# A change to a kernel

A Trainium2 kernel in raw Bass. Each change is traced through the code before it is run; then its result is given, and at the end why.

## The inputs

From the reference program:

~~~python
kernel_name = 'mk_cond_seq_d4_seqx_r8_38a781'
~~~

The reference program's inputs, by name, type and shape:

~~~text
x: float32 [32, 128, 144]
cond_1152: float32 [32, 144]
L0_cond_w_adaln: float32 [144, 864]
L0_cond_b_adaln: float32 [864]
L0_cond_w_qkv: float32 [144, 432]
L0_cond_b_qkv: float32 [432]
L0_cond_w_proj: float32 [144, 144]
L0_cond_b_proj: float32 [144]
L0_cond_w_gate: float32 [144, 4]
L0_cond_w1: float32 [4, 144, 576]
L0_cond_b1: float32 [4, 576]
L0_cond_w2: float32 [4, 576, 144]
L0_cond_b2: float32 [4, 144]
L1_cond_W_qkv: float32 [144, 432]
L1_cond_b_qkv: float32 [432]
L1_cond_W_proj: float32 [144, 144]
L1_cond_b_proj: float32 [144]
L1_cond_W_fc1: float32 [144, 576]
L1_cond_b_fc1: float32 [576]
L1_cond_W_fc2: float32 [576, 144]
L1_cond_b_fc2: float32 [144]
L1_cond_W_ada: float32 [144, 864]
L1_cond_b_ada: float32 [864]
L2_cond_g1: float32 [1]
L2_cond_g2: float32 [1]
L2_cond_qkv_w: float32 [432, 144]
L2_cond_qkv_b: float32 [432]
L2_cond_qg: float32 [1]
L2_cond_kg: float32 [1]
L2_cond_proj_w: float32 [144, 144]
L2_cond_proj_b: float32 [144]
L2_cond_fc1_w: float32 [576, 144]
L2_cond_fc1_b: float32 [576]
L2_cond_fc2_w: float32 [144, 576]
L2_cond_fc2_b: float32 [144]
L2_cond_ada_w: float32 [864, 144]
L2_cond_ada_b: float32 [864]
L3_cond_qkv_w: float32 [144, 432]
L3_cond_qkv_b: float32 [432]
L3_cond_proj_w: float32 [144, 144]
L3_cond_proj_b: float32 [144]
L3_cond_fc1_w: float32 [144, 576]
L3_cond_fc1_b: float32 [576]
L3_cond_fc2_w: float32 [576, 144]
L3_cond_fc2_b: float32 [144]
L3_cond_ada_w: float32 [144, 864]
L3_cond_ada_b: float32 [864]
~~~

## The kernel

This version passes the check below. Parts that the changes do not touch are left out, as marked.

~~~python
import math
from contextlib import ExitStack
import concourse.bass as bass
from concourse import mybir
F32 = mybir.dt.float32
F32R = mybir.dt.float32r
BF16 = mybir.dt.bfloat16
I32 = mybir.dt.int32
ALU = mybir.AluOpType
ACT = mybir.ActivationFunctionType
AX = mybir.AxisListType
B, T, C = 32, 128, 144
H, D = 16, 9
HID = 576
# ... lines 15 to 18 left out
TG = G * T
CM = 128
CR_CH = C - CM
REM = 4 * CR_CH + 2
QK_ROWS = 96
QK_DIMS = QK_ROWS // H
KS = 6 * D
# ... lines 26 to 29 left out
KT = HID // 128 + 1
TAIL = HID - 128 * (KT - 1)
VS = D + 1
# ... lines 33 to 40 left out
def build(nc, io):
    ctx = ExitStack()
    with ctx:
        def sb(name, shape, dt=F32):
            return ctx.enter_context(nc.sbuf_tensor(name, shape, dt))
        def sem(name):
            return ctx.enter_context(nc.semaphore(name))
# ... lines 48 to 76 left out
        hT = sb("hT", [CM, 2, TG])
        hmod = sb("hmod", [REM - 2, TG])
        hhi = sb("hhi", [REM - 2, TG], F32R)
        hr = sb("hr", [REM, 2, TG], F32R)
        parts = sb("parts", [QK_ROWS, 3, 3, TG], BF16)
        res = sb("res", [QK_ROWS, 2, TG])
        qk = sb("qk", [128, 2, 2, 8, TG], BF16)
# ... lines 84 to 91 left out
        OnT = sb("OnT", [CM, TG])
        ohi = sb("ohi", [REM - 2, TG], F32R)
        onr = sb("onr", [REM, TG], F32R)
        gx = sb("gx", [T, 2, 2, C])
        hid = sb("hid", [128, KT, TG])
# ... lines 97 to 110 left out
        vt = wfc1[0:TOK_V[0], L - 1:L + 1, 0:TG]
        vT = hid_f[0:G * D, 0:H * T]
# ... lines 113 to 121 left out
        qk_scr = nc.dram_tensor("qk_scr", [2, 2, 3, D, H, TG], BF16, kind="Internal").ap()
        tok_scr = nc.dram_tensor("tok_scr", [2, 2, G, 3, D, H, T], BF16, kind="Internal").ap()
        v_scr = nc.dram_tensor("v_scr", [2, G, D, H, T], F32, kind="Internal").ap()
        gate_scr = nc.dram_tensor("gate_scr", [L, 2, B, C], F32, kind="Internal").ap()
        q_c, q_x0, q_x1, q_w0 = sem("q_c"), sem("q_x0"), sem("q_x1"), sem("q_w0")
        q_ada = [sem(f"q_ada{l}") for l in range(L)]
        q_w1 = sem("q_w1")
        q_st = [sem(f"q_st{i}") for i in range(NST)]
        q_gs, q_out = sem("q_gs"), sem("q_out")
        q_w, q_r = sem("q_w"), [sem("q_r0"), sem("q_r1")]
        q_vw, q_vr, q_mask = sem("q_vw"), sem("q_vr"), sem("q_mask")
        q_m = [sem("q_m0"), sem("q_m1")]
        q_g = [sem("q_g0"), sem("q_g1")]
        s_ada, s_ht, s_hr, s_qk, s_qt = sem("s_ada"), sem("s_ht"), sem("s_hr"), sem("s_qk"), sem("s_qt")
        s_v, s_sm, s_mt, s_st, s_pv = sem("s_v"), sem("s_sm"), sem("s_mt"), sem("s_st"), sem("s_pv")
        s_ot, s_otok, s_ont, s_onr, s_pj = sem("s_ot"), sem("s_otok"), sem("s_ont"), sem("s_onr"), sem("s_pj")
        s_fc1, s_y, s_lg, s_vt = sem("s_fc1"), sem("s_y"), sem("s_lg"), sem("s_vt")
        a_si, a_gt, a_ht, a_p1, a_qt = sem("a_si"), sem("a_gt"), sem("a_ht"), sem("a_p1"), sem("a_qt")
        a_sq, a_exp, a_v, a_ot, a_ont = sem("a_sq"), sem("a_exp"), sem("a_v"), sem("a_ot"), sem("a_ont")
        a_gelu, a_vt = sem("a_gelu"), sem("a_vt")
        d_set, d_wa, d_ws, d_mod, d_stat = sem("d_set"), sem("d_wa"), sem("d_ws"), sem("d_mod"), sem("d_stat")
        d_mv, d_xn, d_hm, a_ha, d_hr = sem("d_mv"), sem("d_xn"), sem("d_hm"), sem("a_ha"), sem("d_hr")
        d_r1, d_p2, d_sm, d_mt, d_rec = sem("d_r1"), sem("d_p2"), sem("d_sm"), sem("d_mt"), sem("d_rec")
        d_on, a_oa, d_onr, d_gate, d_ss = sem("d_on"), sem("a_oa"), sem("d_onr"), sem("d_gate"), sem("d_ss")
        d_nw, d_qn, d_top, d_cw, d_y = sem("d_nw"), sem("d_qn"), sem("d_top"), sem("d_cw"), sem("d_y")
        d_rep, d_xr, a_ox = sem("d_rep"), sem("d_xr"), sem("a_ox")
        g_zero, g_set, g_ra, g_rb, g_rc = sem("g_zero"), sem("g_set"), sem("g_ra"), sem("g_rb"), sem("g_rc")
        g_rd, g_rs, g_p3, g_x, g_ew = sem("g_rd"), sem("g_rs"), sem("g_p3"), sem("g_x"), sem("g_ew")
        alone = sem("alone")
        block = ctx.enter_context(nc.Block())
        chunks = [("qkv", l) for l in range(1)] + [("proj", 0), ("gate", 0)] + [("fc1", L - 1 + e) for e in range(E)]
        for l in range(1, L):
            chunks += [("qkv", l), ("proj", l), ("fc1", l - 1)]
        NEAR = 2
        WIDTH = {"qkv": 3 * C, "proj": C, "fc1": HID, "gate": E}
        SPLIT = {"qkv": rqkv, "proj": rproj, "fc1": rfc1}
        def written(l, n):
            return 64 * (n + 1) if l < 3 else 64 * 24 + 192 * (n + 1 - 24)
        def read(l, n):
            return 96 * (n + 1) if l < 3 else 96 * 24 + 144 * (n + 1 - 24)
        def fc1_slot(l, e):
            return L - 1 + e if l == 0 else l - 1
        fc1_base = [8 * sum(FC1_OF[:l]) for l in range(L + 1)]
        y_base = [8 * sum(Y_OF[:l]) for l in range(L + 1)]
        @block.sync
        def _(sp):
            def load_chunk(i):
                what, k = chunks[i]
                n = WIDTH[what]
# ... lines 171 to 173 left out
                sp.dma_start(stage[0:4 * CR_CH, i % NST, 0:n], src.unsqueeze(0).to_broadcast([4, CR_CH, n])) \
                    .then_inc(q_st[i % NST], 16)
                if bias is not None:
                    sp.dma_start(stage[4 * CR_CH:REM, i % NST, 0:n], bias.unsqueeze(0).to_broadcast([2, n])) \
# ... lines 178 to 184 left out
            for i, a in enumerate(io.gains):
                sp.dma_start(gains[:, i:i + 1], a.unsqueeze(0).to_broadcast([128, 1])).then_inc(q_c, 16)
# ... lines 187 to 218 left out
            def load_gates(l, w, g, p, n1):
                sp.wait_ge(d_gate, CR + 2 * n1 - 2)
                sp.dma_start(gbuf[:, p, :, :].rearrange("t b c -> t (b c)"),
                             gate_scr[l, w, bass.ds(G * g, G), :].rearrange("b c -> (b c)").unsqueeze(0)
                             .to_broadcast([T, G * C])).then_inc(q_g[p], 16)
            def write_parts(l, n, p):
                for m in range(3):
# ... lines 226 to 228 left out
                    for side in range(2):
                        a = max(0, QK_DIMS * m - D * side)
                        b = min(D, QK_DIMS * (m + 1) - D * side)
                        if a >= b:
                            continue
                        r0 = H * (a + D * side) - QK_ROWS * m
                        src = parts[r0:r0 + H * (b - a), m]
                        if l < 3:
                            sp.dma_start(qk_scr[p, side, :, a:b].rearrange("a d h t -> (d h) a t"), src).then_inc(q_w, 16)
                            continue
                        for part in range(3):
                            sp.dma_start(tok_scr[p, side, :, part, a:b].rearrange("b d h t -> (d h) b t"),
                                         src[:, part].rearrange("r (b t) -> r b t", b=G)).then_inc(q_w, 16)
# ... lines 242 to 246 left out
            def read_parts(l, n, p):
                sp.wait_ge(s_st, CR + 16 * (n - 1))
                sp.wait_ge(q_w, written(l, n))
                for s in range(2):
                    r0 = 64 * s
                    for part in range(3):
                        rows = (3 - part) * D
                        if l < 3:
                            q_src, k_src = (qk_scr[p, side, :, :, 8 * s:8 * s + 8].rearrange("a d h t -> (a d) (h t)")
                                            for side in range(2))
                            dst = qk[r0:r0 + rows, p].rearrange("r s h t -> r s (h t)")
                            sp.dma_start(dst[:, 0], q_src[0:rows]).then_inc(q_r[s], 16)
                            sp.dma_start(dst[:, 1], k_src[D * part:D * part + D].unsqueeze(0)
                                         .to_broadcast([3 - part, D, 8 * TG])).then_inc(q_r[s], 16)
                        else:
                            bs = slice(2 * s, 2 * s + 2)
                            dst = qk[r0:r0 + rows, p].rearrange("r s h t -> r s (h t)") \
                                .rearrange("r s (b x) -> r s b x", b=2)
                            sp.dma_start(dst[:, 0], tok_scr[p, 0].rearrange("b a d h t -> (a d) b (h t)")[0:rows, bs]) \
                                .then_inc(q_r[s], 16)
                            for i in range(3 - part):
                                sp.dma_start(dst[D * i:D * i + D, 1],
                                             tok_scr[p, 1, :, part].rearrange("b d h t -> d b (h t)")[:, bs]) \
                                    .then_inc(q_r[s], 16)
                        r0 += rows
                if l == 3:
                    sp.wait_ge(s_v, CR + 2 * n)
                    sp.sem_inc(alone, 1)
                    sp.wait_ge(q_vw, 32 * (n + 1 - 24))
                    sp.dma_start(vT, v_scr[p].rearrange("b d h t -> (b d) (h t)")).then_inc(q_vr, 16)
            def write_max(l, u, up, b, p):
                if l < 3:
# ... lines 279 to 285 left out
            def attention(l):
# ... lines 287 to 292 left out
                if l == 3:
                    sp.wait_ge(s_st, CR + 16 * n0)
                    for p in range(2):
                        for side in range(2):
                            for r in (KS, 64 + KS):
                                sp.dma_start(qk[r:r + TB, p, side].rearrange("r h t -> r (h t)")
                                             .rearrange("r (x t) -> r x t", t=T),
                                             maskb[:, side, :].unsqueeze(1).to_broadcast([TB, 2 * H, T])) \
                                    .then_inc(q_mask, 16)
# ... lines 302 to 313 stand in the diff
                        if j < 2:
                            write_max(l, u, j % 2, j + 2, p)
                        elif nxt:
# ... lines 317 to 322 stand in the diff
                step(6, 0, False, True)
                step(7, 1, False, False)
            def mlp(l):
                n1 = 16 * l + 8
                load_gates(l, 1, 0, 0, n1)
                def step(g, p):
                    if l == L - 1:
                        sp.wait_ge(g_x, CR + 2 * (n1 + g + 1))
                        sp.dma_start(io.out.rearrange("b t c -> t b c")[:, bass.ds(G * g, G), :],
                                     X[:, bass.ds(G * g, G), :]).then_inc(q_out, 16)
                with sp.Fori(0, 3) as i:
# ... lines 334 to 349 left out
        def _(pe):
# ... lines 351 to 384 left out
            def q_and_k_by_token(l, n, n1, p, where):
                pe.wait_ge(a_ht, CR + 4 * (n1 + 1))
                pe.wait_ge(d_hr, CR + n1 + 1)
                for b, o in where:
                    if o == 2:
                        pe.wait_ge(a_qt, CR + 4 * (n - 16) + b)
                    pe.matmul(bank[o][:, 0:2 * C], hT[:, p, T * b:T * b + T], wqkv[:, l, 0:2 * C],
                              start=True, stop=False)
                    pe.matmul(bank[o][:, 0:2 * C], hr[:, p, T * b:T * b + T], rqkv[:, l, 0:2 * C],
                              start=False, stop=True).then_inc(s_qt, 1)
            def q_and_k(l, n, n1, p, where):
                if l == 2:
                    pe.wait_ge(a_qt, CR + 4 * (n - 16 + 1))
                    pe.wait_ge(d_qn, CR + 8 * (n - 16 + 1))
                    for m, o in where:
                        if o == 2:
                            pe.wait_ge(d_r1, CR + 3 * n + m)
                        for b in range(G):
                            mm = pe.transpose(bank[o][0:QK_ROWS, T * b:T * b + T],
                                              qs[:, b, QK_ROWS * m:QK_ROWS * m + QK_ROWS], ident[:])
                        mm.then_inc(s_qk, 1)
                    return
                pe.wait_ge(a_ht, CR + 4 * (n1 + 1))
                pe.wait_ge(d_hr, CR + n1 + 1)
                for m, o in where:
                    cols = slice(QK_ROWS * m, QK_ROWS * m + QK_ROWS)
                    out = bank[o][0:QK_ROWS, :]
                    if o == 2 and m > 0 and len(where) == 1:
                        pe.wait_ge(d_r1, CR + 3 * n + m)
                    pe.matmul(out, wqkv[:, l, cols], hT[:, p, :], start=True, stop=False)
                    pe.matmul(out, rqkv[:, l, cols], hr[:, p, :], start=False, stop=True).then_inc(s_qk, 1)
# ... lines 416 to 420 left out
            def values(l, p, q):
                if l == 3:
                    for i in range(H // 2):
                        mm = pe.transpose(bank[3 + q][:, G * D * i:G * D * i + G * D],
                                          vT[:, H // 2 * q + i:H * T:H], ident[0:G * D, 0:G * D])
# ... lines 426 to 503 left out
            def attention(l):
# ... lines 505 to 515 left out
                for g in range(2):
# ... lines 517 to 522 left out
                    if l == 2:
                        q_and_k_by_token(l, n0 + g, m0 + g, g, ((0, 0), (1, 1), (2, 3), (3, 4)))
                    q_and_k(l, n0 + g, m0 + g, g, ((0, 0), (1, 1), (2, 2)))
# ... lines 526 to 529 left out
                    elif g == 0:
# ... lines 531 to 536 left out
                    pe.wait_ge(q_vr, 16)
                    values(l, 0, 0)
                    values(l, 0, 1)
                    pe.wait_ge(q_mask, 16 * 8)
                pe.wait_ge(a_v, CR + 2 * (n0 + 1))
                pe.wait_ge(d_hm, CR + 4 * (m0 + 2))
                if l == 2:
                    pe.wait_ge(a_qt, CR + 8)
                for s in range(2):
                    pe.wait_ge(q_r[s], read(l, n0))
                for j in range(3):
                    for c in range(4 if j < 2 else 2):
                        scores_for_max(l, 4 * n0 + j, j, 0, c)
                    if j < 2 and l < 3:
                        turn_max(4 * n0 + j, j)
                pe.wait_ge(d_r1, CR + 3 * (n0 + 2))
                pe.wait_ge(q_m[0], 16 * (2 * n0 + 1))
                for c in range(2):
                    scores(l, 16 * n0 + c, 0, 0, c)
                def step(g, p, f1, nxt):
                    n, n1 = n0 + g, m0 + g
                    weigh.n, weigh.gates = n, 2 * n1
                    for j in range(G):
                        nb = 4 * n + j
                        for c in range(4):
                            K = 4 * nb + c
                            if c < 2 or j < G - 1 or nxt:
                                if c == 2:
                                    pe.wait_ge(q_m[(j + 1) % 2], 16 * (2 * n + (j + 1) // 2 + 1))
                                pe.wait_ge(a_exp, CR + K + 1)
                                b, q = (j, p) if c < 2 else (j + 1, p) if j < G - 1 else (0, 1 - p)
                                scores(l, K + 2, b, q, (c + 2) % 4)
                            weigh(K, nb, j, p, c)
                            if c == 2 and l < 3 and (j < 2 or nxt):
                                if j == 0:
                                    pe.wait_ge(d_gate, CR + 2 * n1)
                                elif j > 1:
                                    pe.wait_ge(d_on, CR + nb - 1)
                                turn_max(nb + 2, j % 2)
                            if nxt and (j, c) in ((1, 2), (2, 0)):
                                pe.wait_ge(q_r[c == 0], read(l, n + 1))
                            ahead, cm = (j + 2, c + 2) if c < 2 else (j + 3, c - 2)
                            if ahead < G:
# ... lines 580 to 605 stand in the diff
                        for q in range(2):
                            if l < 3:
# ... lines 608 to 618 stand in the diff
                            pe.sem_inc(alone, 1)
                        pe.wait_ge(q_vr, 16 * (n - 24 + 2))
                        pe.sem_inc(alone, 1)
                        values(l, 1 - p, 0)
                        values(l, 1 - p, 1)
                    project(l, n)
                    if f1 and l == 2:
# ... lines 626 to 634 stand in the diff
                m0 = 16 * l + 8
                n_last = 8 * (l + 1)
                if l == 0:
                    pe.wait_ge(q_w1, 16 * (2 * (L - 1) + 1 + 4 * (L + E - 1)))
                    pe.wait_ge(d_ws, CR + len(chunks) + 1)
                pe.wait_ge(a_exp, CR + 16 * n_last)
                pe.wait_ge(d_gate, CR + 2 * m0)
                pe.wait_ge(d_onr, CR + n_last)
                def first(e, f0):
                    for m in range(KT):
                        rows = min(128, HID - 128 * m)
                        cols = slice(128 * m, 128 * m + rows)
                        k = fc1_slot(l, e)
                        out = bank[2 + m % 3][0:rows, :]
# ... lines 649 to 655 left out
                def second(e, f0, y0, n1):
                    k = fc1_slot(l, e)
                    for q in range(2):
# ... lines 659 to 662 left out
                        for b in (2 * q, 2 * q + 1):
                            out = bank[5 + q][:, C * (b % 2):C * (b % 2) + C]
                            for t in range(KT):
                                if q == 0 and b == 0:
                                    pe.wait_ge(a_gelu, CR + f0 + t + 1)
                                rows = 128 if t < KT - 1 else TAIL + 1
                                mm = pe.matmul(out, hid[0:rows, t, T * b:T * b + T], wfc2[0:rows, k, t, :],
# ... lines 670 to 677 left out
                def step(g, p, nxt):
                    n1 = m0 + g
                    first.p = p
                    pe.wait_ge(a_ht, CR + 4 * (n1 + 1))
                    pe.wait_ge(d_hr, CR + n1 + 1)
                    if l == 0:
                        pe.wait_ge(d_top, CR + 2 * g)
                        gate_logits(p)
                    for e in range(E if l == 0 else 1):
                        f0 = fc1_base[l] + FC1_OF[l] * g + KT * e
                        first(e, f0)
                        if e == 0 and nxt:
                            t_main(n1 + 1, 1 - p, 0)
                            t_rem(n1 + 1, 1 - p, 1)
                        second(e, f0, y_base[l] + Y_OF[l] * g + 2 * e, n1)
                t_main(m0, 0, 0)
                t_rem(m0, 0, 1)
                with pe.Fori(0, 3) as i:
# ... lines 696 to 707 left out
        def _(act):
# ... lines 709 to 722 left out
            def part1(l, n, q_reuse, tiles=range(3), bank_of=lambda m: m):
                for m in tiles:
                    act.wait_ge(s_qk, CR + 3 * n + m + 1)
                    if m == 0 and q_reuse:
                        act.wait_ge(q_w, written(l, n - 1))
                    act.activation(parts[:, m, 0, :], bank[bank_of(m)][0:QK_ROWS, :], ACT.Copy).then_inc(a_p1, 1)
            def values_t_out(n, q_reuse):
                for m, rows in enumerate(TOK_V):
# ... lines 731 to 733 left out
                    act.activation(vt[0:rows, m, :], bank[3 + m][0:rows, :], ACT.Copy).then_inc(a_vt, 1)
            def head_squares(n, where):
                for b, o in where:
                    r = 4 * (n - 16) + b
                    act.wait_ge(s_qt, CR + r + 1)
                    act.wait_ge(d_ss, CR + r - 1)
                    act.activation(sq[:, b % 2, :], bank[o][:, 0:2 * C], ACT.Square).then_inc(a_sq, 1)
                    act.activation(qs[:, b, :], bank[o][:, 0:2 * C], ACT.Copy).then_inc(a_qt, 1)
            def values_out(l, n, p, q):
                act.wait_ge(s_v, CR + 2 * n + q + 1)
                if l == 3:
                    out = V[:, p, :, VS * H // 2 * q:VS * H // 2 * (q + 1)].rearrange("t b (h e) -> t b h e", e=VS)
                    act.activation(out[:, :, :, 0:D], bank[3 + q][:, 0:2 * C].rearrange("t (h b d) -> t b h d", b=G, d=D),
                                   ACT.Copy).then_inc(a_v, 1)
                    return
                out = V[:, p, 2 * q:2 * q + 2, 0:H * VS].rearrange("t b (h e) -> t b h e", e=VS)[:, :, :, 0:D]
                act.activation(out, bank[3 + q][:, 0:2 * C].rearrange("t (b h d) -> t b h d", b=2, h=H), ACT.Copy) \
                    .then_inc(a_v, 1)
            def attention(l):
                n0, m0 = 8 * l, 16 * l
                scale = 3.0 if l == 2 else float(D) ** -0.5
                for g in range(2):
                    mod_main(l, 0, g, g, m0 + g, 2)
                    round_rem(m0 + g)
                    if l == 2:
                        head_squares(n0 + g, ((0, 0), (1, 1), (2, 3), (3, 4)))
                    part1(l, n0 + g, n0 + g > 0)
# ... lines 761 to 776 left out
                def step(g, p, f1, nxt):
                    n, n1 = n0 + g, m0 + g
                    for j in range(G):
                        nb = 4 * n + j
                        for c in range(4):
                            if c < 2 or j < G - 1 or nxt:
                                weights(4 * nb + c + 2, (c + 2) % 4)
                            if c == 2:
# ... lines 785 to 808 stand in the diff
                    act.activation(Onr[:], On[:, :, CM:C].unsqueeze(2).to_broadcast([T, G, 4, CR_CH]), ACT.Copy) \
                        .then_inc(a_ox, 1)
                    act.wait_ge(s_ont, CR + n + 1)
                    act.activation(OnT[:], bank[7][:], ACT.Copy).then_inc(a_ont, 1)
# ... lines 813 to 828 stand in the diff
                m0 = 16 * l + 8
                func = ACT.Gelu if l == 3 else ACT.Gelu_apprx_tanh
                mod_main(l, 1, 0, 0, m0, 0)
                round_rem(m0)
                if l == 0:
                    act.wait_ge(d_ws, CR + len(chunks) + 1)
                def step(g, p, nxt):
                    for e in range(E if l == 0 else 1):
                        f0 = fc1_base[l] + FC1_OF[l] * g + KT * e
                        y0 = y_base[l] + Y_OF[l] * g + 2 * e
                        for m in range(KT):
                            rows = min(128, HID - 128 * m)
                            act.wait_ge(s_fc1, CR + f0 + m + 1)
                            if m == 0:
                                act.wait_ge(s_y, CR + y0)
                            act.activation(hid[0:rows, m, :], bank[2 + m % 3][0:rows, :], func) \
                                .then_inc(a_gelu, 1)
                        if e == 0 and nxt:
                            mod_main(l, 1, g + 1, 1 - p, m0 + g + 1, 0)
                            round_rem(m0 + g + 1)
                with act.Fori(0, 3) as i:
# ... lines 850 to 866 left out
        def _(dve):
# ... lines 868 to 870 left out
            def split_chunk(i):
                what, k = chunks[i]
                n = WIDTH[what]
                rows = REM - 2 if what == "gate" else REM
                dve.wait_ge(q_st[i % NST], sum((16 if chunks[x][0] == "gate" else 32) for x in range(i % NST, i + 1, NST)))
                st = stage[0:rows, i % NST, 0:n]
                out = rgate[:] if what == "gate" else SPLIT[what][:, k, :]
                dve.wait_ge(d_ws, CR + i)
                dve.tensor_copy(wtmp[0:rows, 0:n], st).then_inc(d_wa, 1)
                dve.wait_ge(d_wa, CR + i + 1)
                dve.scalar_tensor_tensor(out, wtmp[0:rows, 0:n].bitcast(F32), masks[0:rows, 1:2], st,
                                         ALU.mult, ALU.add).then_inc(d_ws, 1)
            def stats(l, which, g, p, n1):
                if not (l == 0 and which == 0):
                    dve.wait_ge(g_x, CR + 2 * (n1 - 7))
                dve.wait_ge(d_mv, CR + 4 * n1)
                for b in range(G):
                    dve.bn_stats(stat[:, b, :], X[:, bass.ds(G * g + b, 1), :].rearrange("t b c -> t (b c)")) \
                        .then_inc(d_stat, 1)
                dve.wait_ge(g_rs, CR + n1 - 1)
                for b in range(G):
                    dve.wait_ge(d_stat, CR + 4 * n1 + b + 1)
                    dve.sem_inc(alone, 1)
                    dve.bn_aggr(mv[:, p, b, :], stat[:, b, :]).then_inc(d_mv, 1)
            def normalise(l, g, p, n1):
                dve.wait_ge(g_rs, CR + n1 + 1)
                dve.wait_ge(s_hr, CR + n1 - 1)
                for b in range(G):
                    x = X[:, bass.ds(G * g + b, 1), :].rearrange("t b c -> t (b c)")
                    if l == 2:
                        dve.tensor_scalar(xn[:, p, b, :], x, rstd[:, p, b:b + 1], None, ALU.mult) \
                            .then_inc(d_xn, 1)
                    else:
                        dve.tensor_scalar(xn[:, p, b, :], x, mv[:, p, b, 0:1], rstd[:, p, b:b + 1],
                                          ALU.subtract, ALU.mult).then_inc(d_xn, 1)
                dve.wait_ge(d_xn, CR + 4 * (n1 + 1))
                dve.tensor_copy(xr[:, p], xn[:, p, :, CM:C].unsqueeze(2).to_broadcast([T, G, 4, CR_CH])) \
                    .then_inc(d_xr, 1)
            def mod_rem(l, which, g, p, n1, o):
                dve.wait_ge(s_hr, CR + n1 + 1)
                dve.wait_ge(d_hr, CR + n1)
                for b in range(G):
                    at = bass.ds(G * g + b, 1)
                    dve.tensor_scalar(hmod[:, T * b:T * b + T], bank[o][0:REM - 2, T * b:T * b + T],
                                      modr[:, l, 2 * which + 1, at], modr[:, l, 2 * which, at], ALU.mult, ALU.add) \
                        .then_inc(d_hm, 1)
# ... lines 917 to 920 left out
            def parts23(l, n, tiles=range(3), bank_of=lambda m: m):
                for m in tiles:
                    i = 3 * n + m
                    dve.wait_ge(a_p1, CR + i + 1)
                    dve.wait_ge(g_p3, CR + (i - 1 if m else i))
                    dve.tensor_tensor(res[:, m % 2, :], bank[bank_of(m)][0:QK_ROWS, :], parts[:, m, 0, :], ALU.subtract) \
                        .then_inc(d_r1, 1)
                    dve.wait_ge(d_r1, CR + i + 1)
                    dve.tensor_copy(parts[:, m, 1, :], res[:, m % 2, :]).then_inc(d_p2, 1)
            def head_sums(n, seqs=range(G)):
                for b in seqs:
                    dve.wait_ge(a_sq, CR + 4 * (n - 16) + b + 1)
                    dve.tensor_reduce(ss[:, b, :].rearrange("t (w h) -> t w h", w=2),
                                      sq[:, b % 2, :].rearrange("t (w d h) -> t w h d", w=2, d=D), AX.X, ALU.add) \
                        .then_inc(d_ss, 1)
            def head_norms(n):
# ... lines 937 to 955 left out
                for b in range(G):
                    for w in range(2):
                        v = qs[:, b, C * w:C * w + C].rearrange("t (d h) -> t d h", d=D)
                        dve.scalar_tensor_tensor(v, v, gains[:, 2 + w:3 + w],
                                                 rs[:, b, H * w:H * w + H].unsqueeze(1).to_broadcast([T, D, H]),
                                                 ALU.mult, ALU.mult).then_inc(d_qn, 1)
            def head_max(l, u, up, c):
# ... lines 963 to 965 left out
                elif c == 0:
# ... lines 967 to 969 left out
            def max_out(u, up):
                dve.wait_ge(s_mt, CR + u + 1)
                if not isinstance(u, int) or u >= 2:
                    dve.wait_ge(q_m[up], max_out.count)
                dve.tensor_copy(mT[:, up, :], bank[7][:].bitcast(BF16)[0:H, 0:T]).then_inc(d_mt, 1)
            def attention(l):
                n0, m0 = 8 * l, 16 * l
                def normed(nb, b):
                    dve.wait_ge(s_otok, CR + nb + 1)
                    o = bank[7][:].rearrange("q (h e) -> q h e", e=32)
                    if b == 0:
                        dve.wait_ge(s_onr, CR + normed.n)
                    dve.reciprocal(rec[:, b % 2, :], o[:, :, D]).then_inc(d_rec, 1)
                    dve.wait_ge(d_rec, CR + nb + 1)
                    dve.tensor_tensor(On[:, b, :].rearrange("q (h d) -> q h d", d=D), o[:, :, 0:D],
                                      rec[:, b % 2, :].unsqueeze(2).to_broadcast([T, H, D]), ALU.mult) \
                        .then_inc(d_on, 1)
# ... lines 987 to 991 left out
                for g in range(2):
                    stats(l, 0, g, g, m0 + g)
                for g in range(2):
                    normalise(l, g, g, m0 + g)
                for g in range(2):
                    mod_rem(l, 0, g, g, m0 + g, 5)
                    split_rem(g, m0 + g)
                    if l == 2:
                        head_sums(n0 + g)
                        head_norms(n0 + g)
# ... lines 1002 to 1007 stand in the diff
                        head_max(l, 4 * n0 + j, j % 2, c)
# ... lines 1009 to 1015 stand in the diff
                    for j in range(G):
# ... lines 1017 to 1068 stand in the diff
                k0 = 16 * g
                cnt = [0]
                def link(ins):
                    cnt[0] += 1
                    ins.then_inc(d_cw, 1)
                    dve.wait_ge(d_cw, CR + k0 + cnt[0])
# ... lines 1075 to 1087 left out
                dve.tensor_tensor(lg[:], lg[:], lmax[:].unsqueeze(2).to_broadcast([T, G, E]), ALU.subtract) \
# ... lines 1089 to 1094 left out
                link(dve.tensor_tensor(cw[:], cw[:], csum[:].unsqueeze(2).to_broadcast([T, G, E]), ALU.mult))
                assert cnt[0] == 16
            def mlp(l):
# ... lines 1098 to 1102 left out
                def step(g, p, nxt, gates):
                    n1 = m0 + g
                    if nxt:
                        stats(l, 1, g + 1, 1 - p, n1 + 1)
                        normalise(l, g + 1, 1 - p, n1 + 1)
                    if l == 0:
                        top2(g, p)
                    if nxt:
                        mod_rem(l, 1, g + 1, 1 - p, n1 + 1, 1)
# ... lines 1112 to 1138 left out
                stats(l, 1, 0, 0, m0)
                normalise(l, 0, 0, m0)
                mod_rem(l, 1, 0, 0, m0, 1)
                split_rem(0, m0)
                with dve.Fori(0, 3) as i:
# ... lines 1144 to 1147 left out
            def replicate(l):
                dve.wait_ge(q_ada[l], 48)
                dve.wait_ge(s_ada, CR + l - 1)
                for a, src in ((0, ada[:, l, :]), (1, adar[:, l, :])):
                    rows = src.shape[0]
                    src = src.rearrange("p (w s c) -> p w s c", w=2, s=3)
                    for w in range(2):
                        out = ada4[0:rows, 2 * (l % 2) + a, 2 * w:2 * w + 2, :].rearrange("p s (r c) -> p s r c", r=4)
                        ins = dve.tensor_copy(out, src[:, w, 0:2, CM:C].unsqueeze(2).to_broadcast([rows, 2, 4, CR_CH]))
# ... lines 1157 to 1196 left out
        def _(pool):
            for x in (g_zero, g_set, g_ra, g_rb, g_rc, g_rd, g_rs, g_p3, g_x, g_ew):
                pool.sem_inc(x, CR)
            def norm_factor(l, which, p, n1):
# ... lines 1201 to 1224 left out
                    pool.tensor_tensor(parts[:, m, 2, :], res[:, m % 2, :], parts[:, m, 1, :], ALU.subtract) \
                        .then_inc(g_p3, 1)
            def add_to_x(g, n1):
                for q in range(2):
                    pool.wait_ge(d_gate, CR + 2 * n1 + q + 1)
                    x = X[:, bass.ds(G * g + 2 * q, 2), :]
# ... lines 1231 to 1239 stand in the diff
                    if f1 and l == 2:
                        part3(l, n0 + g + 2)
                for g in range(2):
# ... lines 1243 to 1253 stand in the diff
                    if nxt:
                        norm_factor(l, 1, 1 - p, m0 + g + 1)
                    if l == 0:
                        pool.wait_ge(d_top, CR + 2 * g + 2)
                        pool.tensor_tensor(cw[:], ebase[:], lg[:], ALU.pow).then_inc(g_ew, 1)
                    add_to_x(g, m0 + g)
                norm_factor(l, 1, 0, m0)
                with pool.Fori(0, 3) as i:
# ... lines 1262 to 1269 left out
            pool.memset(ones[:, :, :, D], 1.0).then_inc(g_set, 1)
# ... lines 1271 to 1276 left out
def kernel(**inputs):
# ... lines 1278 to 1308 left out
    def by_dim(a, n):
        a = np.asarray(a).reshape(-1, 3, H, D)
# ... lines 1311 to 1341 left out
~~~

## The check

Each version is built for the chip and then run in the instruction-level simulator with its race detector on. The run must end, and the outputs must be finite and agree with the reference within bounds. A version can fail by a data race, a semaphore race, a deadlock, NaN or inf, wrong values, a read of memory that it has not written, or a refusal by the build. The simulator fills memory that was never written with NaN and refuses most reads of bytes that still belong to an earlier tile.

## Change 1, to the kernel above

~~~diff
--- before.py
+++ after.py
@@ -302,12 +302,12 @@
                 write_parts(l, n0, 0)
                 read_parts(l, n0, 0)
                 write_parts(l, n0 + 1, 1)
+                read_parts(l, n0 + 1, 1)
                 write_max(l, 4 * n0, 0, 0, 0)
                 write_max(l, 4 * n0 + 1, 1, 1, 0)
                 def step(g, p, f1, nxt):
                     n = n0 + g
                     if nxt:
-                        read_parts(l, n + 1, 1 - p)
                         load_gates(l, 0, g + 1, 1 - p, n1 + g + 1)
                     for j in range(G):
                         u = 4 * n + j + 2
@@ -317,6 +317,7 @@
                             write_max(l, u, j % 2, j - 2, 1 - p)
                     if f1:
                         write_parts(l, n + 2, p)
+                        read_parts(l, n + 2, p)
                 with sp.Fori(0, 3) as i:
                     step(2 * i, 0, True, True)
                     step(2 * i + 1, 1, True, True)
@@ -580,26 +581,24 @@
                                 scores_for_max(l, 4 * n + ahead, ahead, p, cm)
                             elif nxt:
                                 scores_for_max(l, 4 * n + ahead, ahead - G, 1 - p, cm)
-                            if j == 1 and c == 1 and f1:
+                            if j == 0 and c == 3 and f1:
                                 pe.wait_ge(d_r1, CR + 3 * (n + 2))
                                 t_rem(n1 + 2, p, 2)
-                            if j == 2 and c == 0 and f1:
+                            if j == 1 and c == 1 and f1:
                                 pe.wait_ge(d_hm, CR + 4 * (n1 + 3))
                                 t_main(n1 + 2, p, 2)
-                            if f1 and l != 2 and (j, c) == (3, 0):
-                                q_and_k(l, n + 2, n1 + 2, p, ((0, 2),))
-                            if f1 and l == 2 and (j, c) in ((3, 0), (3, 2)):
-                                q_and_k_by_token(l, n + 2, n1 + 2, p, ((c // 2, 2),))
+                            if f1 and l != 2 and (j, c) in ((2, 1), (3, 0)):
+                                q_and_k(l, n + 2, n1 + 2, p, ((j - 2, 2),))
+                            if f1 and l == 2 and (j, c) in ((2, 1), (2, 3), (3, 1), (3, 3)):
+                                q_and_k_by_token(l, n + 2, n1 + 2, p, ((2 * (j - 2) + c // 2, 2),))
                             if c == 3 and j > 0:
                                 if l < 3 and (j < 2 or nxt):
                                     pe.wait_ge(d_mt, CR + nb + 3)
                                 elif l == 3 and j == 1:
                                     pe.wait_ge(d_gate, CR + 2 * n1)
                                 to_tokens(nb - 1, (j - 1) % 2)
-                    if f1 and l == 2:
-                        q_and_k_by_token(l, n + 2, n1 + 2, p, ((2, 2),))
-                    elif f1:
-                        q_and_k(l, n + 2, n1 + 2, p, ((1, 2),))
+                    if f1 and l != 2:
+                        q_and_k(l, n + 2, n1 + 2, p, ((2, 2),))
                     to_tokens(4 * n + 3, 1)
                     if nxt:
                         pe.wait_ge(d_sm, CR + 4 * (4 * n + 6) + 2)
@@ -608,11 +607,7 @@
                                 values(l, 1 - p, q)
                             elif f1:
                                 values_t(p, q)
-                    if f1 and l == 2:
-                        q_and_k_by_token(l, n + 2, n1 + 2, p, ((3, 2),))
                     turn_back(n)
-                    if f1 and l != 2:
-                        q_and_k(l, n + 2, n1 + 2, p, ((2, 2),))
                     if nxt and l == 3:
                         if f1:
                             pe.wait_ge(a_vt, CR + 2 * (n - 24 + 3))
@@ -626,9 +621,11 @@
                         q_and_k(l, n + 2, n1 + 2, p, ((0, 2), (1, 2), (2, 2)))
                     if nxt:
                         pe.wait_ge(a_v, CR + 2 * (n + 2))
-                with pe.Fori(0, 3) as i:
+                with pe.Fori(0, 2) as i:
                     step(2 * i, 0, True, True)
                     step(2 * i + 1, 1, True, True)
+                step(4, 0, True, True)
+                step(5, 1, True, True)
                 step(6, 0, False, True)
                 step(7, 1, False, False)
             def mlp(l):
@@ -785,24 +782,20 @@
                                 weighed_out(nb, j % 2, 0)
                             if j > 0 and c == 0:
                                 weighed_out(nb - 1, (j - 1) % 2, 1)
-                            if j == 2 and c == 0 and f1:
+                            if j == 1 and c == 0 and f1:
                                 round_rem(n1 + 2)
-                            if j == 2 and c == 1 and f1:
+                            if j == 1 and c == 2 and f1:
                                 mod_main(l, 0, g + 2, p, n1 + 2, 2)
-                            if f1 and l != 2 and (j, c) == (3, 0):
-                                part1(l, n + 2, True, (0,), lambda m: 2)
-                            if f1 and l == 2 and (j, c) in ((3, 0), (3, 2)):
-                                head_squares(n + 2, ((c // 2, 2),))
+                            if f1 and l != 2 and (j, c) in ((2, 1), (3, 0)):
+                                part1(l, n + 2, True, (j - 2,), lambda m: 2)
+                            if f1 and l == 2 and (j, c) in ((2, 1), (2, 3), (3, 1), (3, 3)):
+                                head_squares(n + 2, ((2 * (j - 2) + c // 2, 2),))
                     weighed_out(4 * n + 3, 1, 1)
-                    if f1 and l == 2:
-                        head_squares(n + 2, ((2, 2),))
-                    elif f1:
-                        part1(l, n + 2, True, (1,), lambda m: 2)
+                    if f1 and l != 2:
+                        part1(l, n + 2, True, (2,))
                     if nxt and l < 3:
                         values_out(l, n + 1, 1 - p, 0)
                         values_out(l, n + 1, 1 - p, 1)
-                    if f1 and l == 2:
-                        head_squares(n + 2, ((3, 2),))
                     if f1 and l == 3:
                         values_t_out(n + 2, True)
                     act.wait_ge(d_on, CR + 4 * (n + 1))
@@ -813,16 +806,16 @@
                     act.wait_ge(s_onr, CR + n + 1)
                     act.wait_ge(d_onr, CR + n)
                     act.activation(ohi[:], bank[6][0:REM - 2, :], ACT.Copy).then_inc(a_oa, 1)
-                    if f1 and l != 2:
-                        part1(l, n + 2, True, (2,))
                     if nxt and l == 3:
                         values_out(l, n + 1, 1 - p, 0)
                         values_out(l, n + 1, 1 - p, 1)
                     if f1 and l == 2:
                         part1(l, n + 2, True, bank_of=lambda m: 2)
-                with act.Fori(0, 3) as i:
+                with act.Fori(0, 2) as i:
                     step(2 * i, 0, True, True)
                     step(2 * i + 1, 1, True, True)
+                step(4, 0, True, True)
+                step(5, 1, True, True)
                 step(6, 0, False, True)
                 step(7, 1, False, False)
             def mlp(l):
@@ -1002,6 +995,8 @@
                     parts23(l, n0 + g)
                 if l == 0:
                     dve.wait_ge(q_x1, 16)
+                stats(l, 0, 2, 0, m0 + 2)
+                normalise(l, 2, 0, m0 + 2)
                 for j in range(3):
                     for c in range(4 if j < 2 else 2):
                         head_max.count = 16 * (2 * n0 + j // 2)
@@ -1009,7 +1004,7 @@
                     if j < 2 and l < 3:
                         max_out.count = 16 * (2 * n0 + j // 2)
                         max_out(4 * n0 + j, j % 2)
-                def step(g, p, f1, nxt):
+                def step(g, p, f2, f1, nxt):
                     n, n1 = n0 + g, m0 + g
                     normed.n = n
                     gates = 16 * (8 * l + (g - p) // 2 + 1) if isinstance(g, int) else 16 * (8 * l + step.i + 1)
@@ -1017,52 +1012,50 @@
                         nb = 4 * n + j
                         head_max.count = 16 * (2 * n + (j + 1) // 2 + 1)
                         for c in range(4):
-                            if j == 0 and c == 0 and f1:
-                                stats(l, 0, g + 2, p, n1 + 2)
                             if c == 2 and l < 3 and (j < 2 or nxt):
                                 max_out.count = 16 * (2 * n + (j + 2) // 2)
                                 max_out(nb + 2, j % 2)
                             ahead, cm = (j + 2, c + 2) if c < 2 else (j + 3, c - 2)
                             if ahead < G or nxt:
                                 head_max(l, 4 * n + ahead, ahead % 2, cm)
-                            if j == 0 and c == 3 and f1:
-                                normalise(l, g + 2, p, n1 + 2)
+                            if j == 1 and c == 0 and f1:
+                                mod_rem(l, 0, g + 2, p, n1 + 2, 2)
                             if j == 1 and c == 2 and f1:
-                                mod_rem(l, 0, g + 2, p, n1 + 2, 2)
-                            if j == 2 and c == 1 and f1:
                                 split_rem(p, n1 + 2)
+                            if j == 1 and c == 3 and f2:
+                                stats(l, 0, g + 3, 1 - p, n1 + 3)
+                            if j == 2 and c == 3 and f2:
+                                normalise(l, g + 3, 1 - p, n1 + 3)
                             if j > 1 and c == 1:
                                 normed(nb - 2, j - 2)
-                            if f1 and l != 2 and (j, c) == (3, 1):
-                                parts23(l, n + 2, (0,), lambda m: 2)
-                            if f1 and l == 2 and (j, c) in ((3, 1), (3, 3)):
-                                head_sums(n + 2, (c // 2,))
+                            if f1 and l != 2 and (j, c) in ((2, 2), (3, 1)):
+                                parts23(l, n + 2, (j - 2,), lambda m: 2)
+                            if f1 and l == 2 and (j, c) in ((2, 2), (3, 0), (3, 2)):
+                                head_sums(n + 2, (0 if j == 2 else 1 + c // 2,))
                     normed(4 * n + 2, 2)
                     if f1 and l != 2:
-                        parts23(l, n + 2, (1,), lambda m: 2)
-                    if f1 and l == 2:
-                        head_sums(n + 2, (2,))
-                    normed(4 * n + 3, 3)
+                        parts23(l, n + 2, (2,))
                     if f1 and l == 2:
                         head_sums(n + 2, (3,))
+                    normed(4 * n + 3, 3)
                     dve.wait_ge(s_onr, CR + n + 1)
                     dve.wait_ge(a_oa, CR + n + 1)
                     dve.scalar_tensor_tensor(onr[0:REM - 2, :], ohi[:].bitcast(F32), masks[0:REM - 2, 0:1],
                                              bank[6][0:REM - 2, :], ALU.mult, ALU.add).then_inc(d_onr, 1)
-                    if f1 and l != 2:
-                        parts23(l, n + 2, (2,))
                     dve.wait_ge(q_g[p], gates)
                     for q in range(2):
                         add_back(n, n1, p, q)
                     if f1 and l == 2:
                         head_norms(n + 2)
                         parts23(l, n + 2, bank_of=lambda m: 2)
-                with dve.Fori(0, 3) as i:
+                with dve.Fori(0, 2) as i:
                     step.i = i
-                    step(2 * i, 0, True, True)
-                    step(2 * i + 1, 1, True, True)
-                step(6, 0, False, True)
-                step(7, 1, False, False)
+                    step(2 * i, 0, True, True, True)
+                    step(2 * i + 1, 1, True, True, True)
+                step(4, 0, True, True, True)
+                step(5, 1, False, True, True)
+                step(6, 0, False, False, True)
+                step(7, 1, False, False, False)
             def top2(g, p):
                 dve.wait_ge(s_lg, CR + g + 1)
                 lv = bank[7][:, 0:G * E].rearrange("t (b e) -> t b e", e=E)
@@ -1231,9 +1224,10 @@
                     pool.tensor_tensor(x, x, gx[:, q, :, :], ALU.add).then_inc(g_x, 1)
             def attention(l):
                 n0, m0 = 8 * l, 16 * l
-                def step(g, p, f1):
+                def step(g, p, f2, f1):
+                    if f2:
+                        norm_factor(l, 0, 1 - p, m0 + g + 3)
                     if f1:
-                        norm_factor(l, 0, p, m0 + g + 2)
                         if l != 2:
                             part3(l, n0 + g + 2)
                     add_to_x(g, m0 + g)
@@ -1243,11 +1237,14 @@
                     norm_factor(l, 0, g, m0 + g)
                 for g in range(2):
                     part3(l, n0 + g)
-                with pool.Fori(0, 3) as i:
-                    step(2 * i, 0, True)
-                    step(2 * i + 1, 1, True)
-                step(6, 0, False)
-                step(7, 1, False)
+                norm_factor(l, 0, 0, m0 + 2)
+                with pool.Fori(0, 2) as i:
+                    step(2 * i, 0, True, True)
+                    step(2 * i + 1, 1, True, True)
+                step(4, 0, True, True)
+                step(5, 1, False, True)
+                step(6, 0, False, False)
+                step(7, 1, False, False)
             def mlp(l):
                 m0 = 16 * l + 8
                 def step(g, p, nxt):
~~~

### Trace

1. Hunks in order.
   - SP prologue: `read_parts(l, n0 + 1, 1)` now comes directly after `write_parts(l, n0 + 1, 1)`, before both `write_max` calls. It touches `qk[:, 1]`, `qk_scr`/`tok_scr`, `q_r`, `q_w`, `s_st`, and at l == 3 `vT`, `v_scr`, `q_vw`, `q_vr`, `s_v`, `alone`.
   - SP step: `read_parts(n+1)` at the head becomes `read_parts(n+2, p)` at the tail.
   - PE: `t_rem` moves to (0,3) and `t_main` to (1,1), with q/k tiles at (2,1), (3,0) and after the loop (l == 2: four slots). All use bank 2. The loop shrinks to 2 trips plus steps 4 and 5.
   - ACT: `round_rem` at (1,0), `mod_main` at (1,2), `part1`/`head_squares` earlier.
   - DVE: `stats`/`normalise` run one group further ahead (g+3, slot 1-p), with a prologue for group 2. `mod_rem`, `split_rem`, `parts23`, `head_sums` are earlier, with flags `f2`, `f1`.
   - Pool: `norm_factor` runs for group g+3, with a prologue for m0+2.

2. Flags and trips. `Fori(0, 2)` covers g = 0..3, then 4, 5, 6, 7. DVE prepares groups 2 (prologue), 3 at g=0, ..., 7 at g=4; g=5 has `f2` False. Pool matches: m0+2, then m0+g+3 for g=0..4. Group 8 is never touched. SP keeps `Fori(0, 3)`, covering g=0..5, then 6 and 7. Reads: n0 and n0+1 in the prologue, n0+2..n0+7 from g=0..5. Eight each, none missing.

3. Could `stats(l, 0, 2, ...)` in the prologue lack its X? It waits `g_x` at CR + 2*(m0+2-7) = CR + 2*(16l-5). The previous layer's MLP group 2 has n1 = 16l-6 and ends at 2*(16l-5). Equal, so X is finished. Pool's prologue `norm_factor` for m0+2 follows `part3` of both groups, whose inputs DVE emits before `stats`. No cycle.

4. Could the earlier `normalise` overwrite live `xn`? For n1+3 it waits `s_hr` at CR+n1+2, which covers `t_rem(n1+1)` but not the later `t_main(n1+1)`. Earlier in the same DVE step, however, `mod_rem(n1+2)` at (1,0) waits `s_hr` at CR+n1+3, from the `t_rem(n1+2)` that PE issues in the next step, after `t_main(n1+1)`. The Trainium skill's TensorE page says matmuls start and complete in program order, so the read is over. The suspicion closes.

5. Bank 2 chain, g=0, l=0 (n=0). PE (0,3) waits `d_r1` CR+6, all of n=1's tiles, then `t_rem(2)`. DVE (1,0) reads it through `s_hr` and raises `d_hm`; PE (1,1) waits `d_hm` CR+12 before `t_main`. ACT `mod_main` follows at (1,2). PE (2,1) waits `a_ht` CR+12 and `d_hr` CR+3, then tile 0. Tile 1 at (3,0) waits `d_r1` CR+7, supplied by DVE (2,2) after ACT (2,1). Tile 2 waits CR+8, supplied by DVE (3,1). Each supplier precedes without needing the waiting instruction.

6. Pool against DVE: `norm_factor(g+3)` now stands before `part3(n+2)` and needs `stats` at DVE (1,3). DVE tile 0 needs `g_p3` CR+3(n+2), which is the previous group's total; tile 1 the same; tile 2 needs one new `part3`. DVE has passed (1,3) before reaching any of these. No deadlock.
   For l == 2, `head_squares` of sequence 2 at (3,1) needs `d_ss` for sequence 0, given at (2,2); sequence 3 at (3,3) needs the sum of 1, given at (3,0). Both supplied.

7. Steady-state `read_parts(n+2, p)`: it waits `s_st` CR+16*(n+1), meaning every score of n has left `qk[:, p]`. The last such score is issued by PE at (3,1). Before it, PE has waited `q_r[0]` and `q_r[1]` at `read(l, n + 1)`, at (1,2) and (2,0). So increments for n+2 start only after PE's waits for n+1. Middle trip n=3: read 5 waits `s_st` CR+64, after PE's waits at 96*5 = 480. Ordered.
   At l == 3, the `vT` part waits `s_v` CR+2*(n+2), given by `values` for n+1, which follows its own `q_vr` wait. Ordered.

8. Prologue reads, l=0, n0=0. PE waits `pe.wait_ge(q_r[s], read(l, n0))`, that is 96, before the first `scores_for_max`. `read_parts(0, 0, 0)` issues six DMAs of 16 on each `q_r[s]`, total 96. SP then runs `write_parts(l, 1, 1)` and now at once `read_parts(l, 1, 1)`, with six more DMAs on the same `q_r[s]`.
   Does anything hold these until PE has passed 96? The `s_st` wait in the second read is CR+16*(1-1) = CR+0, so no score is needed. The `q_w` wait is `written(0, 1)` = 128, met by the writes of groups 0 and 1. Those writes depend on q/k tiles that PE produces before its `q_r` wait, so they imply nothing about it.

9. Was this held before the change? The read of n0+1 stood in `step`, after `write_max(l, 4 * n0, 0, 0, 0)` and `write_max(l, 4 * n0 + 1, 1, 1, 0)`. The `write_max` waits are left out, but the maxima it stores come from `max_out`, which needs `turn_max`, which PE issues after its `q_r` waits. The data being moved implies such an order, and the change takes the read ahead of it.
   The opening lines of `write_parts` are left out. A wait there on `read` for the old scratch contents would concern n0-1, because slot p alternates; no printed line waits for n0's read. At l == 3 the extra `s_v` wait comes after all the `q_r` DMAs of that call, so it does not order them.

10. Can the counter really be met by the wrong DMAs? The skill's DMA page says completion is not FIFO per issuing engine, and that two in-flight DMAs sharing a semaphore can let a wait pass before the first has landed; it advises one semaphore per in-flight slot. `q_r` is indexed by half s, not by slot p. So 80 from read 0 plus 16 from read 1 satisfies `>= 96` with one DMA of `qk[:, 0]` outstanding. In practice read 0 will often have landed first while the group 1 writes complete, but time is not an order. The same holds in each layer: l=1 waits 96*9 with read 9 already issuable.

11. Weighing. Banks, buffers, trip counts and the dependency cycles examined close. The one open fault is the prologue: PE's wait on `q_r[s]` for n0 can be met by increments belonging to n0+1, at the first attention of layer 0. A stale `qk` read would be its data consequence, but the semaphore condition exists on every schedule. The forecast is a semaphore race on `q_r`.

Verdict before the run: it fails with a semaphore race (chance of passing: 12 in 100).

### Result

The version failed with a semaphore race.

~~~text
SemaphoreRace: SP (I-181) increments semaphore 116:q_r0 from 96 to 112 and is not ordered after PE (I-1699)'s wait for it >= 96, which can be met by SP (I-154) (incremented it to 16), SP (I-155) (incremented it to 32), SP (I-156) (incremented it to 48), SP (I-157) (incremented it to 64), SP (I-158) (incremented it to 80), SP (I-159) (incremented it to 96) and also by SP (I-155) (incremented it to 32), SP (I-156) (incremented it to 48), SP (I-157) (incremented it to 64), SP (I-158) (incremented it to 80), SP (I-159) (incremented it to 96) and this update: on hardware the wait may pass after either.
~~~

## Trying a fix

Steps 8 to 10 found it: I-154 to I-159 are group `n0`'s six increments on `q_r0`, I-181 is the first of `n0 + 1`, and I-1699 is PE's wait for 96. The repair must put the second read behind that wait, as both `write_max` calls likely do.

~~~diff
--- before.py
+++ after.py
@@ -303,7 +303,7 @@
                 read_parts(l, n0, 0)
                 write_parts(l, n0 + 1, 1)
-                read_parts(l, n0 + 1, 1)
                 write_max(l, 4 * n0, 0, 0, 0)
                 write_max(l, 4 * n0 + 1, 1, 1, 0)
+                read_parts(l, n0 + 1, 1)
                 def step(g, p, f1, nxt):
                     n = n0 + g
~~~

SP now issues its reads in the order of the passing kernel: `n0 + 1` after both maxima, and each tail read where the next step's head read stood. The maxima come from scores that PE issues after both `q_r` waits, so the seventh increment follows them. Counts and space are unchanged. The risk left is a second fault in the earlier bank 2 work or the longer `stats` lead, hidden because the run stopped here; the chains recounted show none. Chance of passing: 83 in 100.

The patched version passed the check.

The run confirms that the order is enough; the patched version was not run on a chip. It cures the fault, with more order than needed: `qk[:, 1]` is another slot, yet its read now stands behind both `write_max` calls. It gives up SP's early prologue read and keeps the earlier work of the other engines. That the calls wait on maxima was guessed from left-out lines; which call orders the read is not tested. The try's word "must" was too strict: order behind the six increments that the wait counted, or a semaphore for each slot, would also remove this race.

## Why change 1 failed

For a wait for at least a count, an increment that the wait did not count is safe if it is ordered after the wait or after the increments that it counted. That rule is settled from the tools' source. The first DMA of the second read was ordered after neither.

A chip could be harmed: the Trainium skill's DMA page reports stale data on trn2 for two DMAs in flight on one semaphore. Here PE could use unlanded `qk[:, 0]` (not run).

Before the change, both `write_max` calls stood ahead of the second read.

The trace in hindsight. The forecast was right, and steps 8 to 10 decided it. In step 4, `t_rem(n1+2)` is issued by PE at (0,3) of the same step g; it is "the next step" only when counted from the step that issued `t_main(n1+1)`. Step 3 leaves out layer 0: there `stats` skips the `g_x` wait, and the printed wait on `q_x1` stands before the prologue call.

Step 9 rests on the left-out waits of `write_max` and the left-out opening of `write_parts`. Its route through `max_out` and `turn_max` holds only for `l < 3`; the printed code calls neither at `l == 3`. The failing run settles that this opening does not order the second read after PE's wait. The patched version bears out that the two `write_max` calls together supply the order, though not by which wait.

Steps 4 and 7 also rest on left-out bodies, `t_rem` with `t_main` and `scores`; the patched version keeps those lines and passes. The claim for later layers in step 10 was not shown by a message, since the failing run stopped at the first attention. No second fault was named.

To carry over. When a DMA read for one buffer slot is moved ahead of the consumer's wait for another slot, check whether both increment one semaphore, and whether some mixture of their increments reaches the waited value before all of the first read has landed.
